# A change to a kernel

A Trainium2 kernel in raw Bass. Each change is traced through the code before it is run; then its result is given, and at the end why.

## The inputs

The reference program's inputs, by name, type and shape:

~~~text
x: float32 [8, 56, 128]
ctx_1024: float32 [8, 1500, 128]
L0_xattn_sa_ln_g: float32 [128]
L0_xattn_sa_ln_b: float32 [128]
L0_xattn_sa_in_w: float32 [384, 128]
L0_xattn_sa_in_b: float32 [384]
L0_xattn_sa_out_w: float32 [128, 128]
L0_xattn_sa_out_b: float32 [128]
L0_xattn_ca_q_ln_g: float32 [128]
L0_xattn_ca_q_ln_b: float32 [128]
L0_xattn_ca_kv_ln_g: float32 [128]
L0_xattn_ca_kv_ln_b: float32 [128]
L0_xattn_ca_in_w: float32 [384, 128]
L0_xattn_ca_in_b: float32 [384]
L0_xattn_ca_out_w: float32 [128, 128]
L0_xattn_ca_out_b: float32 [128]
L0_xattn_moe_ln_g: float32 [128]
L0_xattn_moe_ln_b: float32 [128]
L0_xattn_router_w: float32 [8, 128]
L0_xattn_router_b: float32 [8]
L0_xattn_e_fc1_w: float32 [8, 512, 128]
L0_xattn_e_fc1_b: float32 [8, 512]
L0_xattn_e_fc2_w: float32 [8, 128, 512]
L0_xattn_e_fc2_b: float32 [8, 128]
L1_xattn_Wq: float32 [128, 128]
L1_xattn_bq: float32 [128]
L1_xattn_Wk: float32 [128, 128]
L1_xattn_bk: float32 [128]
L1_xattn_Wv: float32 [128, 128]
L1_xattn_bv: float32 [128]
L1_xattn_Wo: float32 [128, 128]
L1_xattn_bo: float32 [128]
L1_xattn_ln_gamma: float32 [128]
L1_xattn_ln_beta: float32 [128]
~~~

## The kernel

This version passes the check below. Parts that the changes do not touch are left out, as marked.

~~~python
from contextlib import ExitStack
import numpy as np
import concourse.bass as bass
from concourse import mybir
ALU = mybir.AluOpType
ACT = mybir.ActivationFunctionType
AX = mybir.AxisListType
F32 = mybir.dt.float32
BF16 = mybir.dt.bfloat16
B, L, D, T = 8, 56, 128, 1500
H, DH = 16, 8
E, DFF = 8, 512
# ... lines 13 to 24 left out
KC = 125
NCH = T // KC
STEPS = NCH
HSTEP = STEPS // 2
TPAD = KC * (NCH - 1) + 128
THIRD = T // 3
CPT = NCH // 3
VW = 9
VCOLS = 160
# ... lines 34 to 52 left out
def spread_tiles(own, per):
    tiles = [(0, j) for j in range(TILES - own, TILES)] + [(1, j) for j in range(TILES)]
    assert sum(map(sum, per)) == len(tiles)
    dealt = iter(tiles)
    return [[[next(dealt) for _ in range(count)] for count in step] for step in per]
STEP_TILES = [spread_tiles(0, per) for per in STEP_TILES]
FIRST_TILES = spread_tiles(TILES - START_TILES, FIRST_TILES)
OWN_MX_STEP, NEXT_MX_STEP = 2, 8
FIRST_OWN_MX_STEP, FIRST_NEXT_MX_STEP = 4, 8
VALUE_STEPS, LAST_VALUE_STEPS = (0, 4, 8), tuple(range(0, STEPS, 2))
# ... lines 63 to 76 stand in the diff
        self.par = c % 2
        self.u = c if it is None else it * 2 + c
    def __add__(self, d):
        return Unit(self.s, self.it, self.c + d)
    def exists(self):
        return 0 <= self.c < B
    def later(self, d):
        g = B * self.s + self.c + d
        return Unit(g // B, None, g % B) if g < 2 * B else None
    def first(self):
# ... lines 87 to 103 left out
    def count(self, per, off):
        base = (B * self.s + self.c) * per + off
        return base if self.it is None else self.it * (2 * per) + base
# ... lines 107 to 112 left out
def wait(eng, sem, value):
    if not isinstance(value, int) or value > 0:
        eng.wait_ge(sem, value)
# ... lines 116 to 120 left out
OUT_MISC = (1, 3, 4)
def token_tiles(n):
    return range(TT) if n < 2 else range(HT * (n % 2), HT * (n % 2 + 1))
def build_kernel(nc, x_in, ctx_in, ctxT_in, watt_in, vec_in, rows_in, rwT_in, w1T_in, w2T_in, b2_in,
                 ident_in, mask_in, out):
    with ExitStack() as ctx:
        def sb(name, shape, dt=F32):
            return ctx.enter_context(nc.sbuf_tensor(name, shape, dt))
        def sem(name):
            return ctx.enter_context(nc.semaphore(name))
        ST = ctx.enter_context(nc.psum_tensor("ST", [128, 2, 2, 512], F32))
        SM = ctx.enter_context(nc.psum_tensor("SM", [128, 2, 512], F32))
        PO = ctx.enter_context(nc.psum_tensor("PO", [128, 512], F32))
        MI = ctx.enter_context(nc.psum_tensor("MI", [128, 512], F32))
        MX = [ST[0:MROWS * 4, k % 2, 0, 4 * PC:4 * PC + L].bitcast(BF16) for k in (NEXT_MX_STEP, OWN_MX_STEP)]
        MX_APART = MI[0:MROWS * 4, 0:L].bitcast(BF16)
# ... lines 137 to 142 stand in the diff
        rwT = sb("rwT", [128, E])
        b2 = sb("b2", [E, 128])
        xt = sb("xt", [TP, TT, D])
        xn = sb("xn", [TP, TT, D])
        hT = sb("hT", [128, N])
        xstat = sb("xstat", [TP, TT, 6])
        xmv = sb("xmv", [TP, TT, 2])
        xvar = sb("xvar", [TP, TT])
        xrstd = sb("xrstd", [TP, TT])
        half_neg = sb("half_neg", [128, 16])
# ... lines 153 to 160 left out
        kf = sb("kf", [128, T])
        kr = sb("kr", [128, T])
        ksplit = [sb(f"ksplit{i}", [128, 3, T], BF16) for i in range(2)]
        kst = [sb(f"kst{i}", [KROWS, PAIRS, TPAD], BF16) for i in range(2)]
        cxs = sb("cxs", [128, 2 * NCH * D])
        cx = [cxs[0:KC, NCH * D * i:NCH * D * (i + 1)].rearrange("p (c d) -> p c d", d=D) for i in range(2)]
        cstat = sb("cstat", [KC, NCH, 6])
        cmv = [sb(f"cmv{i}", [KC, NCH, 2]) for i in range(2)]
        cvar = [sb(f"cvar{i}", [KC, NCH]) for i in range(2)]
        crstd = [sb(f"crstd{i}", [KC, NCH]) for i in range(2)]
        xT = [sb(f"xT{i}", [128, T]) for i in range(2)]
        vaug = [sb(f"vaug{i}", [KC, NCH, VCOLS]) for i in range(2)]
# ... lines 173 to 189 left out
        wabs = sb("wabs", [128, 4])
        mean_w = sb("mean_w", [128, 128])
        gam = sb("gam", [128, 4])
# ... lines 193 to 208 left out
        K_BANKS = (ST[:, 0, 0], ST[:, 0, 1], MI)
        def tile_bank(j, banks):
            if j % banks < banks - 2:
                return ST[0:PC, 1, j % banks, 0:THIRD]
            return SM[0:PC, j % 2, 0:THIRD]
# ... lines 214 to 218 left out
            return vec[:, WB * layer + 2:WB * layer + 3]
        def ln_vec(n, which):
            at = 3 * WB + 2 * n + which
            return vec[:, at:at + 1]
        LN_SA, LN_CAQ, LN_CAKV, LN_MOE, LN_L1 = range(N_LN)
        X_LN = (LN_SA, LN_CAQ, LN_MOE, LN_MOE, LN_L1, LN_L1)
        B1_AT = 3 * WB + 2 * N_LN
        ld_mask, ld_rows, ld_member = sem("ld_mask"), sem("ld_rows"), sem("ld_member")
        ld_x, ld_vec, ld_w, ld_ones = sem("ld_x"), sem("ld_vec"), sem("ld_w"), sem("ld_ones")
        ld_ctx = [sem(f"ld_ctx{i}") for i in range(2)]
# ... lines 229 to 235 stand in the diff
            sem("lnt_full"), sem("hT_ready"), sem("qp_full"), sem("qf_ready"), sem("q1_ready"),
            sem("qr_ready"), sem("q2_ready"), sem("q3_ready"))
        qall_loaded = sem("qall_loaded")
        op_full, x_added = sem("op_full"), sem("x_added")
        sa_qp_full, sa_q, sa_kp_full, sa_k, sa_qbd, sa_vp_full, sa_v_evac, sa_sm_full, sa_max, sa_sub = (
            sem("sa_qp_full"), sem("sa_q"), sem("sa_kp_full"), sem("sa_k"), sem("sa_qbd"), sem("sa_vp_full"),
            sem("sa_v_evac"), sem("sa_sm_full"), sem("sa_max"), sem("sa_sub"))
        sa_exp, sa_tp_full, sa_pt, sa_pv, sa_po, sa_pot, sa_rden, sa_norm, sa_ont, sa_att = (
            sem("sa_exp"), sem("sa_tp_full"), sem("sa_pt"), sem("sa_pv"), sem("sa_po"), sem("sa_pot"),
            sem("sa_rden"), sem("sa_norm"), sem("sa_ont"), sem("sa_att"))
        wabs_ready, gam_full, gam_ready, thr_ready, tern1, tern2, tern3, wq_ready = (
            sem("wabs_ready"), sem("gam_full"), sem("gam_ready"), sem("thr_ready"), sem("tern1"), sem("tern2"),
            sem("tern3"), sem("wq_ready"))
        cstat_ready, cmv_ready, cvar_ready, crstd_ready, cn_ready = (
            sem("cstat_ready"), sem("cmv_ready"), sem("cvar_ready"), sem("crstd_ready"), sem("cn_ready"))
        xt_full, xt_evac, kp_full, k_evac, kr_done, k2_done, k3_done, vp_full, v_evac = (
            sem("xt_full"), sem("xt_evac"), sem("kp_full"), sem("k_evac"), sem("kr_done"), sem("k2_done"),
            sem("k3_done"), sem("vp_full"), sem("v_evac"))
        kst_loaded = [[sem(f"kst_loaded{h}{p}") for p in range(2)] for h in range(2)]
        qst_ready, sm_full, sm_red, nmx_ready, m1_ready, mparts_ready, mx_full, mx_evac = (
            sem("qst_ready"), sem("sm_full"), sem("sm_red"), sem("nmx_ready"), sem("m1_ready"),
            sem("mparts_ready"), sem("mx_full"), sem("mx_evac"))
        q_placed = [[sem(f"q_placed{h}{p}") for p in range(2)] for h in range(2)]
        shift_loaded = [[sem(f"shift_loaded{h}{p}") for p in range(2)] for h in range(2)]
        st_full, exp_done, pv_done, po_evac, pot_full, rden_ready, norm_done, ont_full, ont_evac = (
            sem("st_full"), sem("exp_done"), sem("pv_done"), sem("po_evac"), sem("pot_full"),
            sem("rden_ready"), sem("norm_done"), sem("ont_full"), sem("ont_evac"))
        rt_full, lg_ready, cmp_ready, rank_ready, gexp_in, gexp_done, gate_step, gates_ready = (
            sem("rt_full"), sem("lg_ready"), sem("cmp_ready"), sem("rank_ready"),
            sem("gexp_in"), sem("gexp_done"), sem("gate_step"), sem("gates_ready"))
        gt_full, gT_ready, b2_full, b2_added = sem("gt_full"), sem("gT_ready"), sem("b2_full"), sem("b2_added")
        fc1_full, gelu_done, fc2_step, expert_added = (
            sem("fc1_full"), sem("gelu_done"), sem("fc2_step"), sem("expert_added"))
        stored = sem("stored")
        block = ctx.enter_context(nc.Block())
        @block.sync
        def _(sp):
# ... lines 273 to 275 left out
            sp.dma_start(watt[:], watt_in.rearrange("l w i o -> i l w o")).then_inc(ld_w, 16)
            def load_ctx(n):
                if n.it is not None or n.c >= 2:
                    sp.wait_ge(xt_full, (n + -2).count(3, 3))
                src = ctx_in[bass.ds(n.u, 1)].rearrange("a (p c) d -> (a p) c d", c=NCH)
# ... lines 281 to 307 left out
            sp.wait_ge(padded, 1)
# ... lines 309 to 312 left out
            def restack(n, half):
# ... lines 314 to 317 left out
                for t in range(TERMS):
                    sp.dma_start(kst[n.par][t:SROWS:TERMS, 4 * half:4 * half + 4, 0:T],
                                 ksplit[n.par][64 * half:64 * half + 64, K_PART[t], :]
# ... lines 321 to 355 left out
            u0, u1 = Unit(0, None, 0), Unit(0, None, 1)
            load_ctx(Unit(0, None, 2))
            load_ctx(Unit(0, None, 3))
            restack(u0, 0)
            restack(u0, 1)
            load_qall(0)
            place(u1, 0)
            restack(u1, 0)
# ... lines 364 to 380 left out
        def _(pool):
            nc.gpsimd.memset(half_neg[:], -0.5)
            nc.gpsimd.memset(euler[:], float(np.e))
            nc.gpsimd.memset(mean_w[:], 1.0 / (D * D))
# ... lines 385 to 389 left out
            last.then_inc(padded, 1)
            def spread_q(b):
                pool.wait_ge(sa_q, 1)
                wait(pool, sa_sm_full, b - 1)
# ... lines 394 to 401 left out
            def ctx_rstd(n):
                pool.wait_ge(cvar_ready, n.count(1, 1))
                nc.gpsimd.tensor_tensor(crstd[n.par][:], cvar[n.par][:], half_neg[0:KC, 0:NCH], ALU.pow).then_inc(crstd_ready, 1)
            def ctx_normalise(n, thirds=range(3)):
                pool.wait_ge(crstd_ready, n.count(1, 1))
                for i in thirds:
                    for c in range(CPT * i, CPT * (i + 1)):
                        last = nc.gpsimd.tensor_scalar(cx[n.par][:, c], cx[n.par][:, c], cmv[n.par][:, c, 0:1],
                                                       crstd[n.par][:, c:c + 1], ALU.subtract, ALU.mult)
                    last.then_inc(cn_ready, 1)
            def k_rest(n, i):
                wait(pool, k3_done, n.count(3, i - 2))
                pool.wait_ge(k_evac, n.count(6, 2 * i + 2))
                c = slice(THIRD * i, THIRD * (i + 1))
                nc.gpsimd.tensor_tensor(kr[:, c], kf[:, c], ksplit[n.par][:, 0, c], ALU.subtract).then_inc(kr_done, 1)
            def k_third_part(n, i):
                pool.wait_ge(k2_done, n.count(3, i + 1))
                c = slice(THIRD * i, THIRD * (i + 1))
                nc.gpsimd.tensor_tensor(ksplit[n.par][:, 2, c], kr[:, c], ksplit[n.par][:, 1, c],
                                        ALU.subtract).then_inc(k3_done, 1)
            def gates_exp(h):
                pool.wait_ge(gexp_in, h + 1)
                t = slice(HT * h, HT * (h + 1))
                nc.gpsimd.tensor_tensor(gates[:, t], euler[:, t], lg[:, t], ALU.pow).then_inc(gexp_done, 1)
            def k_parts(n, ln_unit, between=None):
                k_rest(n, 0)
                k_rest(n, 1)
                if between is not None:
# ... lines 430 to 434 left out
                if ln_unit is not None:
                    ctx_rstd(ln_unit)
            def window(n):
# ... lines 438 to 444 left out
                if n.s == 0 and (n + 4).exists():
                    ctx_rstd(n + 4)
                if n.s == 0 and n.c == 5:
                    token_rstd(2)
                if n.s == 1 and n.c == 0:
                    token_rstd(5)
            pool.wait_ge(padded, 1)
            token_rstd(0)
            u0, u1 = Unit(0, None, 0), Unit(0, None, 1)
            pool.wait_ge(ld_mask, 16)
# ... lines 455 to 464 stand in the diff
                    ctx_rstd(u0 + 2)
                if i in (4, 5, 6):
                    ctx_normalise(u1, (i - 4,))
                if i in (9, 10):
                    ctx_normalise(u0 + 2, (i - 9,))
                for kind, unit, third in SA_PIECES.get(i - 1, ()):
                    if kind == "k":
                        k_rest(u0, third)
                for kind, unit, third in SA_PIECES.get(i - 3, ()):
                    if kind == "k":
                        k_third_part(u0, third)
            token_rstd(1)
            ctx_normalise(u0 + 2, (2,))
            k_parts(u1, None)
            ctx_rstd(u0 + 3)
# ... lines 480 to 485 left out
        def _(act):
            def evac_sa_v():
                for i in range(2):
                    act.wait_ge(sa_vp_full, i + 1)
                    if i == 0:
                        act.wait_ge(v_ones, 1)
# ... lines 492 to 494 left out
            def evac_xT(n, thirds=range(3)):
                for i in thirds:
                    act.wait_ge(xt_full, n.count(3, i + 1))
                    if i == 0 and (n.it is not None or n.c >= 2):
                        act.wait_ge(vp_full, (n + -2).count(3, 3))
                    nc.scalar.activation(xT[n.par][:, THIRD * i:THIRD * (i + 1)], MI[:, 0:THIRD], ACT.Identity,
                                         bias=ln_vec(LN_CAKV, 1), scale=ln_vec(LN_CAKV, 0)).then_inc(xt_evac, 1)
            def evac_k(n, i, bank=MI):
                act.wait_ge(kp_full, n.count(3, i + 1))
                if i == 0:
# ... lines 505 to 510 stand in the diff
                                     bias=bias_k(n.s + 1)).then_inc(k_evac, 1)
            def evac_v(n, i):
                act.wait_ge(vp_full, n.count(3, i + 1))
                if i == 0:
                    if n.s == 0 and n.c < 2:
                        act.wait_ge(v_ones, 2)
                    else:
                        act.wait_ge(pv_done, (n + -2).count(STEPS, STEPS))
                dst = vaug[n.par][:, CPT * i:CPT * (i + 1), 0:H * VW].rearrange(
                    "k b (h c) -> k b h c", c=VW)[:, :, :, 0:DH]
                nc.scalar.activation(dst, MI[0:KC, :].rearrange("k (b h c) -> k b h c", b=CPT, c=DH),
                                     ACT.Copy).then_inc(v_evac, 1)
            def evac_mx(n, half):
# ... lines 524 to 527 left out
                bank = MX_APART if n.s == 1 and n.c == 0 and half == 0 else MX[half]
                nc.scalar.activation(mrow[:, half, :], bank, ACT.Copy
# ... lines 530 to 534 left out
            def exp_step(n, k):
                act.wait_ge(st_full, n.count(STEPS, k + 1))
                wait(act, pv_done, n.count(STEPS, k + 1 - PTB))
                nc.scalar.activation(PT[:, k % PTB], ST[:, k % 2, :, 0:4 * PC], ACT.Exp, scale=SCALE
                                     ).then_inc(exp_done, 1)
            def evac_po(n):
                act.wait_ge(pv_done, n.count(STEPS, STEPS))
                nc.scalar.activation(po[:], PO[:, 0:2 * PC], ACT.Copy).then_inc(po_evac, 1)
            def evac_on(n, bank=OT):
                act.wait_ge(ld_vec, 16)
                act.wait_ge(ont_full, n.count(1, 1))
                nc.scalar.activation(attnT[:, bass.ds(n.u * L, L)], bank, ACT.Identity,
# ... lines 547 to 578 left out
            nc.scalar.activation(identb[:], ident[:], ACT.Copy).then_inc(identb_ready, 1)
            act.wait_ge(ld_vec, 16)
            act.wait_ge(sa_kp_full, 1)
            nc.scalar.activation(k_sa[:], PO[:, 0:N], ACT.Identity, bias=bias_k(0)).then_inc(sa_k, 1)
            evac_sa_v()
            u0, u1 = Unit(0, None, 0), Unit(0, None, 1)
# ... lines 585 to 590 left out
            for i in range(SA_STEPS):
                pieces = SA_PIECES.get(i, ())
# ... lines 593 to 599 left out
                if 0 <= i - 1 < B:
                    b = i - 1
                    act.wait_ge(sa_tp_full, b + 1)
                    wait(act, sa_pv, b - 1)
# ... lines 604 to 607 left out
                if 0 <= i - 2 < B:
                    b = i - 2
                    act.wait_ge(sa_pv, b + 1)
                    wait(act, sa_pot, b)
                    nc.scalar.activation(po[:], PO[:, 0:2 * PC], ACT.Copy).then_inc(sa_po, 1)
                if len(pieces) > 1:
                    evac_piece(*pieces[1])
            for i in range(3):
                evac_k(u1, i, K_BANKS[i])
# ... lines 617 to 619 left out
            def gelu(h, i):
                g = CHUNKS * h + i
                act.wait_ge(fc1_full, g + 1)
                wait(act, fc2_step, g + 1 - CPE)
                nc.scalar.activation(h1[:, i % CPE], ST[:, 0, i % 2, 0:HN], ACT.Gelu,
                                     bias=vec[:, B1_AT + i:B1_AT + i + 1]).then_inc(gelu_done, 1)
            for h in range(2):
# ... lines 627 to 630 left out
                for i in range(CHUNKS):
                    if i + FC1_AHEAD < CHUNKS:
                        gelu(h, i + FC1_AHEAD)
                    if h == 0 and i == TAIL_FORTH:
                        evac_on(last, MI[:, 0:L])
# ... lines 636 to 642 left out
        def _(dve):
            def token_stats(n):
# ... lines 645 to 659 left out
                nc.vector.tensor_scalar(xvar[:, ts[0]:ts[-1] + 1], xmv[:, ts[0]:ts[-1] + 1, 1], EPS, None, ALU.add
                                        ).then_inc(xvar_ready, 1)
            def token_normalise(n):
                dve.wait_ge(xrstd_ready, n + 1)
                for t in token_tiles(n):
                    last = nc.vector.tensor_scalar(xn[:, t], xt[:, t], xmv[:, t, 0:1], xrstd[:, t:t + 1],
                                                   ALU.subtract, ALU.mult)
                last.then_inc(xn_ready, 1)
            def token_gain(n):
# ... lines 669 to 672 left out
                src = SM[:, 0, 0:N] if n < 2 else MI[:, 0:HN]
                nc.vector.tensor_scalar(hT[:, cols], src, ln_vec(X_LN[n], 0), ln_vec(X_LN[n], 1),
                                        ALU.mult, ALU.add).then_inc(hT_ready, 1)
            def split_q(n, parts=range(3)):
                c = slice(0, N) if n == 0 else slice(HN * (n - 1), HN * n)
                src, layer = (SM[:, 0, 0:N], 1) if n == 0 else (MI[:, 0:HN], 2)
                if 0 in parts:
# ... lines 680 to 682 left out
                    nc.vector.tensor_scalar(qf[:, c], src, bias_q(layer), None, ALU.add).then_inc(qf_ready, 1)
                    dve.wait_ge(qf_ready, n + 1)
                    nc.vector.tensor_copy(qsplit[:, 0, c], qf[:, c]).then_inc(q1_ready, 1)
                if 1 in parts:
                    dve.wait_ge(q1_ready, n + 1)
                    nc.vector.tensor_tensor(qr[:, c], qf[:, c], qsplit[:, 0, c], ALU.subtract).then_inc(qr_ready, 1)
                    dve.wait_ge(qr_ready, n + 1)
                    nc.vector.tensor_copy(qsplit[:, 1, c], qr[:, c]).then_inc(q2_ready, 1)
                if 2 in parts:
                    dve.wait_ge(q2_ready, n + 1)
                    nc.vector.tensor_tensor(qsplit[:, 2, c], qr[:, c], qsplit[:, 1, c], ALU.subtract
                                            ).then_inc(q3_ready, 1)
            def ctx_stats(n, chunks):
                if chunks[0] == 0:
                    dve.wait_ge(ld_ctx[n.par], n.par_count(16, 16))
                for c in chunks:
                    last = nc.vector.bn_stats(cstat[:, c], cx[n.par][:, c])
                if chunks[-1] == NCH - 1:
                    last.then_inc(cstat_ready, 1)
            def ctx_aggregate(n):
                for c in range(NCH):
                    last = nc.vector.bn_aggr(cmv[n.par][:, c], cstat[:, c])
                last.then_inc(cmv_ready, 1)
                dve.wait_ge(cmv_ready, n.count(1, 1))
                nc.vector.tensor_scalar(cvar[n.par][:], cmv[n.par][:, :, 1], EPS, None, ALU.add).then_inc(cvar_ready, 1)
            def ctx_normalise(n, thirds=range(3)):
                dve.wait_ge(crstd_ready, n.count(1, 1))
                for i in thirds:
                    for c in range(CPT * i, CPT * (i + 1)):
                        last = nc.vector.tensor_scalar(cx[n.par][:, c], cx[n.par][:, c], cmv[n.par][:, c, 0:1],
# ... lines 713 to 721 stand in the diff
                                        ALU.max).then_inc(sm_red, 1)
            def max_parts(n, half):
                dve.wait_ge(sm_red, n.count(TILES, TILES // 2 * (half + 1)))
                nc.vector.tensor_reduce(nmx[:], mxp[:, 4 * half:4 * half + 4], AX.X, ALU.max, negate=True
                                        ).then_inc(nmx_ready, 1)
                wait(dve, mx_full, n.count(2, half))
                dve.wait_ge(nmx_ready, n.count(2, half + 1))
                nc.vector.tensor_copy(mparts[:, 0], nmx[:]).then_inc(m1_ready, 1)
                dve.wait_ge(m1_ready, n.count(2, half + 1))
                nc.vector.tensor_tensor(mparts[:, 1], nmx[:], mparts[:, 0], ALU.subtract).then_inc(mparts_ready, 1)
# ... lines 732 to 750 left out
            def normalise_unit(n):
                normalise(MI, pot_full, rden_ready, norm_done, n.count(1, 1), n.count(1, 1), n.par)
            def add_projection(n):
# ... lines 754 to 756 left out
                bank = MI if n in OUT_MISC else PO
                nc.vector.tensor_tensor(xt[:, t], xt[:, t],
                                        bank[0:TP, 0:D * len(ts)].rearrange("p (t d) -> p t d", d=D),
                                        ALU.add).then_inc(x_added, 1)
            def router_ranks(h):
# ... lines 762 to 766 left out
                nc.vector.tensor_tensor(lg[:, t], MI[0:TP, 0:HT * E].rearrange("p (t e) -> p t e", t=HT), rb, ALU.add
# ... lines 768 to 774 left out
                nc.vector.tensor_reduce(top[:, 0, t], lg[:, t], AX.X, ALU.max).then_inc(cmp_ready, 1)
# ... lines 776 to 780 left out
                nc.vector.tensor_tensor(both, both, eq, ALU.add).then_inc(cmp_ready, 1)
                dve.wait_ge(cmp_ready, 3 * h + 3)
                nc.vector.tensor_reduce(rank[:, t], cmp[:, 0, t], AX.X, ALU.add)
                nc.vector.tensor_tensor(lg[:, t], lg[:, t], top[:, 0, t].unsqueeze(2).broadcast_to([TP, HT, E]),
                                        ALU.subtract).then_inc(gexp_in, 1)
                dve.wait_ge(gexp_in, h + 1)
                nc.vector.tensor_scalar(rank[:, t], rank[:, t], 1.5, None, ALU.is_lt).then_inc(rank_ready, 1)
            def router_gates(h):
# ... lines 789 to 793 left out
                nc.vector.tensor_reduce(top[:, 1, t], gates[:, t], AX.X, ALU.add).then_inc(gate_step, 1)
# ... lines 795 to 799 left out
            def copy_gates(h):
                dve.wait_ge(gt_full, h + 1)
                nc.vector.tensor_copy(gT[:, HN * h:HN * (h + 1)], MI[0:E, 0:HN]).then_inc(gT_ready, 1)
            def add_b2(h):
                t = slice(HT * h, HT * (h + 1))
                dve.wait_ge(b2_full, h + 1)
                nc.vector.tensor_tensor(xt[:, t], xt[:, t], MI[0:TP, 0:HT * D].rearrange("p (t d) -> p t d", d=D),
                                        ALU.add).then_inc(b2_added, 1)
            def add_expert(h, e):
# ... lines 809 to 812 left out
                wait(dve, expert_added, E * h + e)
                for t in range(HT):
                    tile = HT * h + t
                    last = nc.vector.scalar_tensor_tensor(
                        out=xt[:, tile], in0=ST[0:TP, 1, e % 2, D * t:D * (t + 1)], scalar=gates[:, tile, e:e + 1],
                        in1=xt[:, tile], op0=ALU.mult, op1=ALU.add)
                last.then_inc(expert_added, 1)
            def ternary_weights(m):
                if m == 0:
                    dve.wait_ge(gam_ready, 1)
                    nc.vector.tensor_scalar(thr[:, 0], gam[:], EPS, 0.5, ALU.add, ALU.mult)
                    nc.vector.tensor_scalar(thr[:, 1], gam[:], EPS, -0.5, ALU.add, ALU.mult).then_inc(thr_ready, 1)
                if 1 <= m <= 4:
                    w = m - 1
                    dve.wait_ge(thr_ready, 1)
                    nc.vector.tensor_scalar(wt[:, 0, w], watt[:, 2, w], thr[:, 0, w:w + 1], None, ALU.is_gt)
                    nc.vector.tensor_scalar(wt[:, 1, w], watt[:, 2, w], thr[:, 1, w:w + 1], None, ALU.is_lt
                                            ).then_inc(tern1, 1)
                if m == 5:
                    dve.wait_ge(tern1, 4)
                    nc.vector.tensor_tensor(wt[:, 0], wt[:, 0], wt[:, 1], ALU.subtract).then_inc(tern2, 1)
                if 6 <= m <= 9:
                    w = m - 6
                    dve.wait_ge(tern2, 1)
                    nc.vector.scalar_tensor_tensor(out=wt[:, 1, w], in0=wt[:, 0, w], scalar=gam[:, w:w + 1],
                                                   in1=watt[:, 2, w], op0=ALU.mult, op1=ALU.subtract).then_inc(tern3, 1)
                if m == 10:
                    dve.wait_ge(tern3, 4)
                    nc.vector.tensor_tensor(watt[:, 2], watt[:, 2], wt[:, 1], ALU.add).then_inc(wq_ready, 1)
            def window(n):
# ... lines 843 to 846 left out
                for k in range(STEPS):
# ... lines 848 to 850 left out
                        if k == 0 and not n.first():
                            max_parts(n, 1)
                    if nxt.exists():
                        for ahead, j in tiles[1:]:
                            reduce_tile(n + ahead, j)
                            if not ahead and j == TILES - 1:
                                max_parts(n, 1)
                        if (1, TILES // 2 - 1) in tiles:
                            max_parts(nxt, 0)
                    if k == BACK_STEP and (n + -1).exists():
# ... lines 861 to 866 stand in the diff
                        add_projection(1)
                    if n.s == 0 and (n.c, k) == (5, 11):
                        token_stats(2)
                    if n.s == 0 and (n.c, k) == (6, 9):
                        token_normalise(2)
                    if n.s == 0 and (n.c, k) == LN_AT:
                        token_gain(2)
                    if n.s == 0 and (n.c, k) == (7, 0):
                        router_ranks(0)
                    if n.s == 0 and (n.c, k) == (7, 5):
# ... lines 877 to 886 left out
                        split_q(2, (SPLIT2_AT.index((n.c, k)),))
                    if n.s == 1 and (n.c, k) == (7, 5):
                        add_projection(3)
                    if n.s == 1 and (n.c, k) == (7, 11):
                        add_projection(4)
                    if ln_unit is not None:
                        if k in (5, 6, 7, 8):
                            ctx_stats(ln_unit, range(3 * (k - 5), 3 * (k - 4)))
                        if k == 10:
                            dve.wait_ge(cstat_ready, ln_unit.count(1, 1))
# ... lines 897 to 917 stand in the diff
                    wait(dve, sa_sub, i)
                    scores = SM[0:PC, 0, 0:N].rearrange("q (p k) -> q p k", p=PAIRS)
                    nc.vector.tensor_reduce(nmx_sa[:], scores, AX.X, ALU.max, negate=True).then_inc(sa_max, 1)
                    dve.wait_ge(sa_max, i + 1)
                    wait(dve, sa_tp_full, i - 1)
                    nc.vector.tensor_tensor(p_sa[:, i % 2], scores,
                                            nmx_sa[:].unsqueeze(2).broadcast_to([PC, PAIRS, L]), ALU.add
                                            ).then_inc(sa_sub, 1)
                if 0 <= i - 3 < B:
                    normalise(SM[:, 1], sa_pot, sa_rden, sa_norm, i - 2, i - 2, (i - 3) % 2)
                for kind, unit, third in SA_PIECES.get(i - 2, ()):
# ... lines 929 to 941 stand in the diff
                    ctx_stats(u0 + 2, every)
# ... lines 943 to 948 stand in the diff
            ctx_stats(u0 + 3, range(5))
            token_gain(1)
            split_q(0)
            ctx_stats(u0 + 3, range(5, NCH))
            dve.wait_ge(cstat_ready, (u0 + 3).count(1, 1))
            ctx_aggregate(u0 + 3)
            first = u0
            place_q(first, 0)
            for j in range(START_TILES):
# ... lines 958 to 1006 left out
        def _(pe):
            mm = nc.tensor.matmul
            def misc_free(prev):
                if prev is not None:
                    pe.wait_ge(*prev)
            def transpose_tokens(n, prev=None):
                misc_free(prev)
                pe.wait_ge(xn_ready, n + 1)
                for i, t in enumerate(token_tiles(n)):
                    bank = SM[:, 0] if n < 2 else MI
                    last = nc.tensor.transpose(bank[:, TP * i:TP * (i + 1)], xn[:, t], ident[0:TP, 0:TP])
                last.then_inc(lnt_full, 1)
                return hT_ready, n + 1
            def project_q(n, ln, prev=None):
                misc_free(prev)
                pe.wait_ge(hT_ready, ln + 1)
                if n == 0:
                    mm(SM[:, 0, 0:N], watt[:, 1, 0], hT[:], start=True, stop=True).then_inc(qp_full, 1)
                else:
                    mm(MI[:, 0:HN], watt[:, 2, 0], hT[:, HN * (n - 1):HN * n], start=True, stop=True
                       ).then_inc(qp_full, 1)
                return qf_ready, n + 1
            def project_out(n, done, prev=None):
                misc_free(prev)
                layer = OUT_LAYER[n]
                bank = MI if n in OUT_MISC else PO
                for i, t in enumerate(OUT_PARTS[n]):
                    tile = bank[0:TP, D * i:D * (i + 1)]
                    mm(tile, ones_row[:], rows[0:1, D * layer:D * (layer + 1)], start=True, stop=False)
                    if i == 0:
                        pe.wait_ge(*done)
                    last = mm(tile, attnT[:, TP * t:TP * (t + 1)], watt[:, layer, 3], start=False, stop=True)
                last.then_inc(op_full, 1)
                return x_added, n + 1
            def router(h, prev):
                misc_free(prev)
                pe.wait_ge(hT_ready, 3 + h)
                for t in range(HT):
                    at = HN * h + TP * t
                    last = mm(MI[0:TP, E * t:E * (t + 1)], hT[:, at:at + TP], rwT[:], start=True, stop=True)
                last.then_inc(rt_full, 1)
                return lg_ready, h + 1
            def transpose_gates(h, prev):
                misc_free(prev)
                pe.wait_ge(gates_ready, h + 1)
                for t in range(HT):
                    last = nc.tensor.transpose(MI[0:E, TP * t:TP * (t + 1)], gates[:, HT * h + t], ident[0:TP, 0:TP])
                last.then_inc(gt_full, 1)
                return gT_ready, h + 1
            def project_b2(h, prev):
                misc_free(prev)
                for t in range(HT):
                    at = HN * h + TP * t
                    last = mm(MI[0:TP, D * t:D * (t + 1)], gT[:, at:at + TP], b2[:], start=True, stop=True)
                last.then_inc(b2_full, 1)
                return b2_added, h + 1
            def transpose_ctx(n, i, prev):
                misc_free(prev)
                pe.wait_ge(cn_ready, n.count(3, i + 1))
                for c in range(CPT):
                    last = nc.tensor.transpose(MI[:, KC * c:KC * (c + 1)], cx[n.par][:, CPT * i + c],
# ... lines 1068 to 1070 left out
            def project_k(n, i, prev, bank=MI):
                misc_free(prev)
# ... lines 1073 to 1076 left out
                mm(bank[:, 0:THIRD], watt[:, n.s + 1, 1], xT[n.par][:, THIRD * i:THIRD * (i + 1)],
                   start=True, stop=True).then_inc(kp_full, 1)
                return k_evac, n.count(6, 2 * i + 2)
            def project_v(n, i, prev):
                misc_free(prev)
                if i == 0 and n.s == 0:
                    pe.wait_ge(xt_evac, n.count(3, 3))
                for c in range(CPT):
                    at = KC * (CPT * i + c)
                    last = mm(MI[0:KC, D * c:D * (c + 1)], xT[n.par][:, at:at + KC], watt[:, n.s + 1, 2],
# ... lines 1087 to 1092 stand in the diff
                return last
            def transpose_max(n, half):
                if n.first() and half == 0:
                    pe.wait_ge(identb_ready, 1)
                pe.wait_ge(mparts_ready, n.count(2, half + 1))
                bank = MX_APART if n.s == 1 and n.c == 0 and half == 0 else MX[half]
                nc.tensor.transpose(bank, mparts[:].rearrange("q m p -> q (m p)"),
                                    identb[0:PC, 0:PC]).then_inc(mx_full, 1)
            def transpose_po(back):
                rows_of = ident[:].rearrange("k (p x) -> k p x", x=32)
                for half in range(2):
                    for hh in range(2):
                        at = 4 * VW * (2 * half + hh)
                        last = mm(back[0:L, at:at + 4 * VW], po[:, PC * half + L * hh:PC * half + L * (hh + 1)],
# ... lines 1107 to 1109 left out
            def output_back(n, prev):
                misc_free(prev)
                pe.wait_ge(po_evac, n.count(1, 1))
                transpose_po(MI).then_inc(pot_full, 1)
                return norm_done, n.count(1, 1)
            def output_forth(n, bank=OT):
                pe.wait_ge(norm_done, n.count(1, 1))
                mm(bank, on[:, n.par].rearrange("q h d -> q (h d)"), ident[0:L, 0:L], start=True, stop=True
                   ).then_inc(ont_full, 1)
            def scores(n, k):
# ... lines 1120 to 1122 left out
                wait(pe, exp_done, n.count(STEPS, k - 1))
                for cc in range(2):
                    at = KC * (2 * (k % HSTEP) + cc)
                    for p in range(4):
                        last = mm(ST[:, k % 2, cc, PC * p:PC * (p + 1)], kst[n.par][:, 4 * half + p, at:at + 128],
# ... lines 1128 to 1141 left out
            def max_tile(n, j, banks=2):
# ... lines 1143 to 1148 left out
                wait(pe, sm_red, n.count(TILES, j + 1 - banks))
                at = THIRD * (j % 3)
                mm(tile_bank(j, banks), qst[n.par][0:SROWS, j // 3], kst[n.par][0:SROWS, j // 3, at:at + THIRD],
                   start=True, stop=True).then_inc(sm_full, 1)
            def values(n, k):
                half = k // HSTEP
                pe.wait_ge(exp_done, n.count(STEPS, k + 1))
                if k == 0:
                    wait(pe, po_evac, n.count(1, 0))
                if k < HSTEP:
                    pe.wait_ge(v_evac, n.count(3, (2 * k + 1) // CPT + 1))
                for cc in range(2):
                    c = 2 * (k % HSTEP) + cc
                    for p in range(4):
                        at = 2 * VW * (4 * half + p)
                        last = mm(PO[32 * p:32 * p + 32, PC * half:PC * (half + 1)], vaug[n.par][:, c, at:at + 32],
# ... lines 1165 to 1167 left out
            def window(n, prev):
                nxt, k_unit, prv = n.later(1), n.later(2), n + -1
                ln_unit = n + 3 if n.s == 0 and (n + 3).exists() else None
                for k in range(STEPS):
# ... lines 1172 to 1174 left out
                        max_tile(n + ahead, j)
                    for of, past in n.values(k):
                        values(of, past)
                    for ahead, j in middle:
                        max_tile(n + ahead, j)
                    if 0 <= k - K_STEP < 3 and k_unit is not None:
                        if k_unit.s == 1 and k_unit.c == 0 and k == K_STEP:
                            pe.wait_ge(wq_ready, 1)
                        prev = project_k(k_unit, k - K_STEP, prev)
                    if k == BACK_STEP and prv.exists():
# ... lines 1185 to 1190 stand in the diff
                        prev = project_out(1, (ont_evac, B // 2), prev)
                    if n.s == 0 and (n.c, k) == LN_AT:
                        prev = transpose_tokens(2, prev)
                    if n.s == 0 and (n.c, k) == ROUTER_AT:
                        prev = router(0, prev)
                    if n.s == 0 and (n.c, k) == GATES_AT:
                        prev = transpose_gates(0, prev)
                    if n.s == 0 and (n.c, k) == B2_AT:
                        prev = project_b2(0, prev)
                    if n.s == 1 and (n.c, k) == LN5_AT:
                        prev = transpose_tokens(5, prev)
                    if n.s == 1 and (n.c, k) == Q2_AT:
                        prev = project_q(2, 5, prev)
                    if n.s == 1 and (n.c, k) == (7, 3):
                        prev = project_out(3, (ont_evac, B + B // 2), prev)
                    if n.s == 1 and (n.c, k) == (7, 10):
                        prev = project_out(4, (ont_evac, B + B - 2), prev)
                    for ahead, j in back:
                        max_tile(n + ahead, j)
                return prev
            def run_pass(s, prev):
# ... lines 1212 to 1218 stand in the diff
            pe.wait_ge(hT_ready, 1)
            mm(MI[:, 0:N], watt[:, 0, 0], hT[:], start=True, stop=True).then_inc(sa_qp_full, 1)
            mm(PO[:, 0:N], watt[:, 0, 1], hT[:], start=True, stop=True).then_inc(sa_kp_full, 1)
            for i in range(2):
                for c in range(4):
                    b = 4 * i + c
# ... lines 1225 to 1235 stand in the diff
                    return transpose_ctx(n, third, prev)
                return project_k(n, third, prev)
            for i in range(SA_STEPS):
                pieces = SA_PIECES.get(i, ())
                if i < B:
                    pe.wait_ge(sa_qbd, i + 1)
                    if i == 0:
                        pe.wait_ge(sa_k, 1)
                    wait(pe, sa_sub, i)
                    for p in range(PAIRS):
                        last = mm(SM[0:PC, 0, L * p:L * (p + 1)],
# ... lines 1247 to 1252 stand in the diff
                    b = i - 1
                    pe.wait_ge(sa_exp, b + 1)
                    if b == 0:
                        pe.wait_ge(sa_v_evac, 2)
                    wait(pe, sa_pt, b - 1)
                    for p in range(PAIRS):
                        last = nc.tensor.transpose(ST[0:L, b % 2, p // 4, PC * (p % 4):PC * (p % 4 + 1)],
                                                   p_sa[:, b % 2, p], ident[0:PC, 0:PC])
                    last.then_inc(sa_tp_full, 1)
                if 0 <= i - 4 < B:
# ... lines 1263 to 1270 left out
                if 0 <= i - 2 < B:
# ... lines 1272 to 1275 left out
                    wait(pe, sa_po, b)
                    for p in range(PAIRS):
                        half, q = p // 4, p % 4
                        last = mm(PO[32 * q:32 * q + 32, PC * half:PC * (half + 1)],
# ... lines 1280 to 1285 left out
                if 0 <= i - 3 < B:
                    b = i - 3
                    pe.wait_ge(sa_po, b + 1)
                    wait(pe, sa_norm, b)
                    transpose_po(SM[:, 1]).then_inc(sa_pot, 1)
            pe.wait_ge(ld_rows, 48)
            project_out(0, (sa_att, B))
            prev = project_k_apart(u1, prev)
            transpose_tokens(1)
            pe.wait_ge(padded, 1)
            pe.wait_ge(ld_ones, 32)
            project_q(0, 1)
            for j in range(START_TILES):
                max_tile(u0, j, banks=4)
                if j in (1, 4, 7):
                    prev = project_v(u0, j // 3, prev)
                if j in (10, 13, 16):
                    prev = transpose_ctx(u0 + 2, (10, 13, 16).index(j), prev)
                if j == TILES // 2 + 3:
                    transpose_max(u0, 0)
            prev = run_pass(0, prev)
            last, v0 = Unit(0, None, B - 1), Unit(1, None, 0)
            def fc1(h, i):
# ... lines 1309 to 1317 left out
                mm(ST[:, 0, i % 2, 0:HN], w1s[i // CPE][:, D * (i % CPE):D * (i % CPE + 1)], hT[:, HN * h:HN * (h + 1)],
                   start=True, stop=True).then_inc(fc1_full, 1)
            def fc2(h, i):
                e, c = i // CPE, i % CPE
                pe.wait_ge(gelu_done, CHUNKS * h + i + 1)
                if c == 0:
                    wait(pe, expert_added, E * h + e - 1)
                for t in range(HT):
                    mm_of = mm(ST[0:TP, 1, e % 2, D * t:D * (t + 1)], h1[:, c, TP * t:TP * (t + 1)], w2s[e][:, c],
# ... lines 1327 to 1332 left out
            for i in range(CHUNKS):
# ... lines 1334 to 1338 left out
                if i == TAIL_FORTH:
                    output_forth(last, MI[:, 0:L])
# ... lines 1341 to 1353 left out
            for i in range(CHUNKS):
# ... lines 1355 to 1363 left out
                if i == V0_MAX:
                    misc_free(prev)
# ... lines 1366 to 1381 left out
def kernel(**inputs):
# ... lines 1383 to 1401 left out
    before = np.tril(np.ones((E, E), np.float32), -1)
    arrays = {
# ... lines 1404 to 1406 left out
        "watt": np.stack(weights),
# ... lines 1408 to 1427 left out
~~~

## The check

Each version is built for the chip and then run in the instruction-level simulator with its race detector on. The run must end, and the outputs must be finite and agree with the reference within bounds. A version can fail by a data race, a semaphore race, a deadlock, NaN or inf, wrong values, a read of memory that it has not written, or a refusal by the build. The simulator fills memory that was never written with NaN and refuses most reads of bytes that still belong to an earlier tile.

## Change 1, to the kernel above

~~~diff
--- before.py
+++ after.py
@@ -63,14 +63,15 @@
 OUT_AT, LN_AT, ROUTER_AT, GATES_AT, B2_AT = (5, 10), (6, 10), (6, 11), (7, 9), (7, 11)
 LN5_AT, Q2_AT = (0, 10), (1, 10)
 SPLIT2_AT = ((1, 11), (2, 0), (2, 1))
+WABS_AT, GAM_AT = (3, 3), (3, 8)
 TERNARY_AT = ((4, 5), (4, 6), (4, 7), (4, 9), (4, 10), (4, 11), (5, 4), (5, 5), (5, 6), (5, 7), (5, 9))
 TAIL_BACK, TAIL_FORTH, TAIL_OUT, TAIL_LN, TAIL_ROUTER, TAIL_GATES, TAIL_B2 = 1, 3, 5, 9, 11, 18, 20
 TAIL_EXP, V0_PLACE = 15, 10
 V0_LN, V0_Q, V0_MAX = 4, 6, 21
 V0_TILES = {i: ((2 * (i - 13), 2 * (i - 13) + 1) if i < 19 else (i - 7,)) for i in range(13, CHUNKS - 1)}
 SA_STEPS = B + 4
-SA_PIECES = {1: (("t", 0, 0), ("t", 0, 1)), 2: (("t", 0, 2),), 3: (("k", 0, 0),), 4: (("k", 0, 1),),
-             5: (("k", 0, 2),), 7: (("t", 1, 0),), 8: (("t", 1, 1),), 9: (("t", 1, 2),)}
+SA_PIECES = {2: (("t", 0, 0), ("t", 0, 1)), 3: (("t", 0, 2),), 4: (("k", 0, 0),), 5: (("k", 0, 1),),
+             6: (("k", 0, 2),), 7: (("t", 1, 0),), 8: (("t", 1, 1),), 9: (("t", 1, 2),)}
 class Unit:
     def __init__(self, s, it, c):
         self.s, self.it, self.c = s, it, c
@@ -137,6 +138,7 @@
         OT = ST[:, FORTH_STEP % 2, 1, 4 * PC:4 * PC + L]
         ident = sb("ident", [128, 128])
         identb = sb("identb", [128, 128], BF16)
+        steady = sb("steady", [128, 256], BF16)
         vec = sb("vec", [128, 3 * WB + 2 * N_LN + E * CPE])
         rows = sb("rows", [TP, 3 * D + E + E * E])
         watt = sb("watt", [128, 3, 4, 128])
@@ -229,7 +231,7 @@
         ld_xT = [sem(f"ld_xT{i}") for i in range(2)]
         ld_exp = [sem(f"ld_exp{i}") for i in range(E)]
         padded, v_ones = sem("padded"), sem("v_ones")
-        identb_ready = sem("identb_ready")
+        identb_ready, steady_ready = sem("identb_ready"), sem("steady_ready")
         xstat_ready, xmv_ready, xvar_ready, xrstd_ready, xn_ready = (
             sem("xstat_ready"), sem("xmv_ready"), sem("xvar_ready"), sem("xrstd_ready"), sem("xn_ready"))
         lnt_full, hT_ready, qp_full, qf_ready, q1_ready, qr_ready, q2_ready, q3_ready = (
@@ -455,10 +457,10 @@
             spread_q(0)
             spread_q(1)
             for i in range(SA_STEPS):
+                if i == 0:
+                    ctx_rstd(u0)
                 if i + 2 < B:
                     spread_q(i + 2)
-                if i == 0:
-                    ctx_rstd(u0)
                 if i == 3:
                     ctx_rstd(u1)
                 if i == 8:
@@ -505,6 +507,7 @@
                     for half in range(2):
                         wait(act, kst_loaded[half][n.par], n.par_count(16 * TERMS, 0))
                 wait(act, kr_done, n.count(3, i - 2))
+                wait(act, k2_done, n.count(3, i - 2))
                 c = slice(THIRD * i, THIRD * (i + 1))
                 nc.scalar.activation(kf[:, c], bank[:, 0:THIRD], ACT.Identity, bias=bias_k(n.s + 1)).then_inc(k_evac, 1)
                 nc.scalar.activation(ksplit[n.par][:, 0, c], bank[:, 0:THIRD], ACT.Identity,
@@ -713,9 +716,10 @@
                                                        crstd[n.par][:, c:c + 1], ALU.subtract, ALU.mult)
                     last.then_inc(cn_ready, 1)
             def k_second_part(n, i):
-                dve.wait_ge(kr_done, n.count(3, i + 1))
+                dve.wait_ge(k_evac, n.count(6, 2 * i + 2))
                 c = slice(THIRD * i, THIRD * (i + 1))
-                nc.vector.tensor_copy(ksplit[n.par][:, 1, c], kr[:, c]).then_inc(k2_done, 1)
+                nc.vector.tensor_tensor(ksplit[n.par][:, 1, c], kf[:, c], ksplit[n.par][:, 0, c], ALU.subtract
+                                        ).then_inc(k2_done, 1)
             def reduce_tile(n, j, banks=2):
                 dve.wait_ge(sm_full, n.count(TILES, j + 1))
                 nc.vector.tensor_reduce(mxp[:, j // 3, j % 3:j % 3 + 1], tile_bank(j, banks), AX.X,
@@ -861,6 +865,12 @@
                         normalise_unit(n + -1)
                     if 0 <= k - K_STEP - 1 < 3 and k_unit is not None:
                         k_second_part(k_unit, k - K_STEP - 1)
+                    if n.s == 0 and (n.c, k) == WABS_AT:
+                        nc.vector.tensor_reduce(wabs[:], watt[:, 2], AX.X, ALU.add, apply_absolute_value=True
+                                                ).then_inc(wabs_ready, 1)
+                    if n.s == 0 and (n.c, k) == GAM_AT:
+                        dve.wait_ge(gam_full, 1)
+                        nc.vector.tensor_copy(gam[:], MI[:, 0:4]).then_inc(gam_ready, 1)
                     if n.s == 0 and (n.c, k) in TERNARY_AT:
                         ternary_weights(TERNARY_AT.index((n.c, k)))
                     if n.s == 0 and (n.c, k) == OUT_AT:
@@ -897,21 +907,17 @@
                             ctx_aggregate(ln_unit)
             every = range(NCH)
             u0, u1 = Unit(0, None, 0), Unit(0, None, 1)
+            nc.vector.memset(steady[:], 1.0).then_inc(steady_ready, 1)
             nc.vector.memset(vaug_sa[:], 1.0).then_inc(v_ones, 1)
             token_stats(0)
             token_normalise(0)
             token_gain(0)
-            for buf in vaug:
-                last = nc.vector.memset(buf[:], 1.0)
-            last.then_inc(v_ones, 1)
             dve.wait_ge(ld_mask, 16)
             dve.wait_ge(sa_qp_full, 1)
             nc.vector.tensor_scalar(q_sa[:], MI[:, 0:N], bias_q(0), None, ALU.add).then_inc(sa_q, 1)
             ctx_stats(u0, every)
             dve.wait_ge(cstat_ready, u0.count(1, 1))
             ctx_aggregate(u0)
-            nc.vector.tensor_reduce(wabs[:], watt[:, 2], AX.X, ALU.add, apply_absolute_value=True
-                                    ).then_inc(wabs_ready, 1)
             for i in range(SA_STEPS):
                 if i < B:
                     dve.wait_ge(sa_sm_full, i + 1)
@@ -929,13 +935,12 @@
                     if kind == "k":
                         k_second_part(u0, third)
                 if i == 0:
-                    dve.wait_ge(gam_full, 1)
-                    nc.vector.tensor_copy(gam[:], MI[:, 0:4]).then_inc(gam_ready, 1)
+                    ctx_stats(u1, range(5))
+                if i == 1:
                     ctx_normalise(u0, (0, 1))
-                if i == 1:
+                    ctx_stats(u1, range(5, NCH))
+                if i == 2:
                     ctx_normalise(u0, (2,))
-                    ctx_stats(u1, every)
-                if i == 2:
                     dve.wait_ge(cstat_ready, u1.count(1, 1))
                     ctx_aggregate(u1)
                 if i == 6:
@@ -943,6 +948,9 @@
                 if i == 7:
                     dve.wait_ge(cstat_ready, (u0 + 2).count(1, 1))
                     ctx_aggregate(u0 + 2)
+            for buf in vaug:
+                last = nc.vector.memset(buf[:], 1.0)
+            last.then_inc(v_ones, 1)
             add_projection(0)
             token_stats(1)
             token_normalise(1)
@@ -1087,6 +1095,11 @@
                               start=True, stop=True)
                 last.then_inc(vp_full, 1)
                 return v_evac, n.count(3, i + 1)
+            def mean_weights(prev):
+                misc_free(prev)
+                pe.wait_ge(wabs_ready, 1)
+                mm(MI[:, 0:4], mean_w[:], wabs[:], start=True, stop=True).then_inc(gam_full, 1)
+                return gam_ready, 1
             def project_k_apart(n, prev):
                 for i in range(3):
                     last = project_k(n, i, prev, K_BANKS[i])
@@ -1185,6 +1198,8 @@
                         prev = output_back(prv, prev)
                     if 0 <= k - V_STEP < 3 and nxt is not None:
                         prev = project_v(nxt, k - V_STEP, prev)
+                    if n.s == 0 and (n.c, k) == GAM_AT:
+                        prev = mean_weights(prev)
                     if 0 <= k - CTX_STEP < 3 and ln_unit is not None:
                         prev = transpose_ctx(ln_unit, k - CTX_STEP, prev)
                     if n.s == 0 and (n.c, k) == OUT_AT:
@@ -1212,7 +1227,12 @@
                 for c in range(B):
                     prev = window(Unit(s, None, c), prev)
                 return prev
+            def keep_busy(bank, count):
+                for _ in range(count):
+                    mm(bank[:, 256:512], steady[:, 0:128], steady[:], start=True, stop=True)
             u0, u1 = Unit(0, None, 0), Unit(0, None, 1)
+            pe.wait_ge(steady_ready, 1)
+            keep_busy(PO, 28)
             pe.wait_ge(ld_x, 32)
             transpose_tokens(0)
             pe.wait_ge(ld_w, 16)
@@ -1225,11 +1245,7 @@
                     last = mm(ST[0:L, 0, i, D * c:D * (c + 1)], hT[:, L * b:L * (b + 1)], watt[:, 0, 2],
                               start=True, stop=True)
                 last.then_inc(sa_vp_full, 1)
-            pe.wait_ge(sa_q, 1)
-            pe.wait_ge(wabs_ready, 1)
-            pe.wait_ge(padded, 1)
-            mm(MI[:, 0:4], mean_w[:], wabs[:], start=True, stop=True).then_inc(gam_full, 1)
-            prev = (gam_ready, 1)
+            prev = (sa_q, 1)
             def piece(kind, unit, third, prev):
                 n = Unit(0, None, unit)
                 if kind == "t":
@@ -1247,6 +1263,8 @@
                                   qbd[:, i % 2, 2 * p:2 * p + 2].rearrange("n h q -> n (h q)"),
                                   k_sa[:, L * i:L * (i + 1)], start=True, stop=True)
                     last.then_inc(sa_sm_full, 1)
+                    if i < 2:
+                        keep_busy(SM[:, 1], 8)
                 if pieces:
                     prev = piece(*pieces[0], prev)
                 if 0 <= i - 1 < B:
~~~

### Trace

1. Hunks in order.
- Constants: WABS_AT (3,3) and GAM_AT (3,8) are new. SA_PIECES moves u0's "t" pieces to i=2,3 and its "k" pieces to i=4,5,6.
- New SBUF `steady` [128,256] bf16, and new semaphore `steady_ready`.
- Pool: `ctx_rstd(u0)` moves before `spread_q(2)` at i=0.
- ACT `evac_k`: an added wait on `k2_done`.
- DVE `k_second_part`: waits `k_evac`, reads kf and ksplit[0], no longer reads kr or waits `kr_done`.
- DVE window: wabs reduce at (3,3), gam copy from MI at (3,8).
- DVE prologue: `steady` memset added, vaug memsets moved after the SA loop, wabs and gam removed, ctx_stats(u1) split over i=0,1, ctx_normalise(u0) moved to i=1,2, aggregate(u1) at i=2.
- PE: `mean_weights` at (3,8), `keep_busy` on PO (28) and SM[:,1] (8 each for i=0,1), `prev = (sa_q, 1)`, and the waits on wabs_ready, padded and sa_q removed.

2. `steady` and keep_busy. DVE's `memset(steady[:], 1.0).then_inc(steady_ready, 1)` is its first printed instruction of the prologue, and PE waits for 1 before the first matmul. Operands: stationary [128,128] bf16, moving [128,256] bf16, output [128,256] fp32 at columns 256..511 of one bank, all legal. PO then takes `mm(PO[:, 0:N])` with N=448 and start=True. Both writers are TensorE, whose matmuls complete in program order, and nobody reads the ones first. The growth is 512 bytes per partition; no total can be formed.

3. Does keep_busy(SM[:,1]) at i=0,1 meet a reader of that bank? `transpose_po(SM[:, 1])` runs for i-3>=0 and the later attention stage for i-4>=0. DVE reads only `SM[0:PC, 0, 0:N]` at i=0,1, another bank. The first DVE reader of SM[:,1] is `normalise` at i=3, behind sa_pot. The start=True transposes write columns 0..143, clear of the junk in columns 256..511. No collision arises.

4. MI after the gam removal. The q matmul writes MI, and DVE reads it with an increment of sa_q. The first MI user is now the piece at i=2, through `prev = (sa_q, 1)`. What of the removed `padded` wait? PE waits `sa_qbd` >= 1 from Pool, and Pool executes `pool.wait_ge(padded, 1)` first, so ones_row and other Pool-set memory are ordered transitively. mean_w is read at (3,8), after PE's own printed `padded` wait.

5. vaug memsets. v_ones reaches 1 from vaug_sa and 2 after the SA loop. ACT's evac_sa_v needs 1. evac_v(u0) needs 2 and stands after evac_k(u1). DVE's memsets carry no wait of their own. PE reads vaug only behind v_evac.

6. Context statistics. cstat is one buffer: ctx_stats(u1) at i=0 overwrites what bn_aggr(u0) read. `dve.wait_ge(cmv_ready, ...)` inside ctx_aggregate(u0) covers those reads. ctx_stats(u1) finishes at i=1, cstat_ready(2) is waited at i=2, and Pool's ctx_rstd(u1) at i=3 waits cvar_ready 2. Pool normalises u1 at i=4,5,6, and PE transposes u1 at i=7,8,9. DVE normalises u0 thirds 0 and 1 at i=1 for PE's i=2, and third 2 at i=2 for i=3. DVE's i=1 needs crstd 1, which Pool produces before spread_q(2). No cycle appears.

7. gam in the window. At (3,3) DVE reduces watt[:,2]; ternary_weights first changes it at (5,9). At (3,8) PE does misc_free(prev), waits wabs_ready and fills MI[:,0:4]. DVE waits gam_full, copies, and the returned (gam_ready,1) guards the next MI writer. The DVE reduces of that step precede the gam wait, so PE's max tiles are served. ternary m=0 at (4,5) waits gam_ready. This closes.

8. kf and ksplit with the new k_second_part. For u0, i=0 it waits k_evac >= 2, both ACT outputs of that third; for i=2 it waits >= 6. kf is overwritten by evac_k(u1,0), which waits kr_done >= 1 and k2_done >= 1, so both readers are done. The value bf16(kf-k0) equals the former rounded kr. ksplit[1] of the same parity is released through ACT's kst_loaded wait, which k_evac inherits. These edges hold.

9. Who now orders kr? Writer, Pool: `tensor_tensor(kr[:, c], kf..., ksplit[..0..]).then_inc(kr_done, 1)`. Reader, Pool: `pool.wait_ge(k2_done, n.count(3, i + 1))`, then `tensor_tensor(ksplit[..2..], kr[:, c], ...)`. Formerly k2_done came from a DVE copy that itself waited kr_done >= i+1, so waiting k2_done proved kr had landed. Now k2_done comes from DVE waiting only on k_evac, so it proves nothing about kr.

10. Hand run for u0, third 0. The k piece is i=4. Pool issues k_rest at i=5 (`SA_PIECES.get(i - 1)`), DVE's second part is at i=6, and Pool's third part at i=7. Pool waits in between: crstd_ready 2 for u1 (produced at i=3), k_evac 4 and 6, `k3_done` with count <= 0 skipped, the spread_q waits, then k2_done 1. Does ACT pass kr_done on through k_evac? evac_k(u0,i) waits kr_done of i-2 <= 0, which is skipped. Spread_q's last call is at i=5, before that step's k_rest. Third 1 is similar: k_rest at i=6, third part at i=8. The ctx_rstd at i=8 waits cvar_ready, which DVE reaches without kr_done.

11. Does Pool program order suffice? The language rule says same-engine waits are often required. The GPSIMD Engine Reference in the Trainium skill says completion gates what waits on the semaphore and does not hold back the next Pool instruction; its stale-read warning concerns partitions of a different core, while here each core reads partitions it wrote itself. So on silicon the exposure may be mild. The kernel, however, treats Pool-to-Pool as unordered: `pool.wait_ge(padded, 1)` waits for Pool's own memsets, ctx_normalise waits Pool's own crstd_ready, and k_rest waits k3_done solely for Pool's own earlier read of kr. With a detector that follows completion through semaphores, the read of kr in step 10 has no edge from its write. In k_parts part of the order is left out, but u0 already shows the case in printed lines.

12. Weighing. Every moved block, keep_busy and the gam path close. One fault remains: kr is read by k_third_part without any wait that implies kr_done. Values would probably be right because the Pool work is in order, so the expected report is a data race on kr, first at SA step 7. The doubt is whether the detector counts same-core Pool order as ordering.

Verdict before the run: it fails with a data race (chance of passing: 24 in 100).

### Result

The version failed with a data race.

~~~text
RaceCondition: Single-core race (core 0)
READ(kr) without proper synchronization with prior op WRITE(kr) which is Pool instruction #34, but this READ is only synchronized with Pool instructions through #24.
Prior Instruction I-541 :  PL TensorTensor wait:S[k_evac]>=2 out=[dt.float32@kr_set:[[1500, 128], [1, 500]]] in=[dt.float32@kf_set:[[1500, 128], [1, 500]], dt.bfloat16@ksplit0_set:[[4500, 128], [1, 500]]] op=AluOpType.subtract  update:S[kr_done]++1
Current Instruction I-552 :  PL TensorTensor wait:S[k2_done]>=1 out=[dt.bfloat16@ksplit0_set+3000:[[4500, 128], [1, 500]]] in=[dt.float32@kr_set:[[1500, 128], [1, 500]], dt.bfloat16@ksplit0_set+1500:[[4500, 128], [1, 500]]] op=AluOpType.subtract  update:S[k3_done]++1
~~~

## Trying a fix

Step 9 found it: I-541 is `k_rest`, which writes `kr` and raises `kr_done`; I-552 is `k_third_part`, which waits only for `k2_done` >= 1. Pool #34 lies past the known #24. The reader needs its own `kr_done` wait; `k_second_part` can then stay independent of `kr`.

~~~diff
--- before.py
+++ after.py
@@ -418,4 +418,5 @@
                 nc.gpsimd.tensor_tensor(kr[:, c], kf[:, c], ksplit[n.par][:, 0, c], ALU.subtract).then_inc(kr_done, 1)
             def k_third_part(n, i):
+                pool.wait_ge(kr_done, n.count(3, i + 1))
                 pool.wait_ge(k2_done, n.count(3, i + 1))
                 c = slice(THIRD * i, THIRD * (i + 1))
~~~

`kr_done` rises once per third, so count i + 1 includes exactly the write that this third reads, for every unit. For unit 0 `k_rest` is issued two steps before its third part, so Pool cannot wait for its own future. No memory is added. The remaining risk is a hidden fault: at (3, 8) a context transpose waiting for `gam_ready` ahead of a tile in `back` could deadlock, which depends on step constants that are left out. Chance of passing: 85 in 100.

The patched version passed the check.

The run confirms that one wait on `kr_done` clears the message and that no second fault appears in the simulator; the patched version was not run on a chip. The deadlock that the forecast named, a guess at left-out step constants, did not occur. The patch supplies the edge that the detector found missing and gives up no part of the change, since the read needs this write anyway. What it cures is the order that the check asks for; no fault on a chip was shown. Putting the `kr_done` wait back into `k_second_part` would also give `k2_done` its old meaning, but it would take back that part's independence of `kr`. That each `k_rest` in `k_parts` stands before its third part rests partly on left-out lines; the passing run found no deadlock there.

## Why change 1 failed

The deciding rule is the message's: Pool program order does not count as ordering without a wait or an explicit drain. In the passing kernel `k_second_part` waited `kr_done` and copied kr, so `k2_done` vouched for the write, and the Pool reader inherited that order.

On a chip, the GPSIMD Engine Reference puts the stale-read hazard on partitions that a different core wrote. Both instructions cover all 128 partitions from the same start, so each core reads back its own 16, and other Pool work lies between. By that page only the checker objects; this was not run on a chip.

The trace in hindsight. The trace's forecast was right. Step 9 decided it, by asking what `k2_done` proves once DVE stops waiting `kr_done`; step 10 found the exact pair, third 0 with the read at i=7.

Step 10 is false in one item: it lists "the spread_q waits" among those in between. The last `spread_q` call is at i=5 (5+2=7<8) and precedes that step's `k_rest`, so none lies between; the step's own later sentence says so. The finding is unaffected.

Step 3's "start=True transposes" and step 5's place of evac_v(u0) rest on left-out lines.

The failing run settles step 12's doubt: the detector does not take same-core Pool order as ordering. The patched version passed with the single wait whose absence step 9 described.

To carry over. When a change makes a producer stop waiting on a semaphore or stop reading a buffer, list every later wait on that producer's own semaphore and check which other writes and reads it used to vouch for, including a write by the same engine that waits, as with Pool's read here of what Pool itself wrote.
